# Reordering the layer-0 attention loop across engines and widening the score contraction to all 128 rows in layer 1

A Trainium2 kernel in raw Bass, reviewed for correctness before it was run.

## The reference

~~~python
import numpy as np
import jax
import jax.numpy as jnp
def _softmax(x, axis=-1):
    return jax.nn.softmax(x, axis=axis)
def _gelu(x):
    return jax.nn.gelu(x, approximate=True)
def _silu(x):
    return jax.nn.silu(x)
def _sigmoid(x):
    return jax.nn.sigmoid(x)
def _layernorm(x, axis=-1, eps=1e-05):
    m = jnp.mean(x, axis=axis, keepdims=True)
    v = jnp.var(x, axis=axis, keepdims=True)
    return (x - m) / jnp.sqrt(v + eps)
def _scatter_add(tgt, idx, src, axis=0):
    return tgt.at[idx].add(src)
def _segment_sum(src, seg, n):
    return jax.ops.segment_sum(src, seg, n)
kernel_name = 'mk_xattn_seq_d2_seqx_r8_a01c1d'
def setup_inputs(seed: int=0):
    np.random.seed(seed)
    _w = jnp.asarray
    def _rec_inputs():
        import jax
        import jax.numpy as jnp
        _rk = jax.random.key(seed)
        x = -0.0001661 + 0.9999 * jax.random.normal(jax.random.fold_in(_rk, 1), (2, 512, 128), jnp.float32)
        _lenS = 512 - jax.random.randint(jax.random.fold_in(_rk, 7), (2,), 0, max(1, 512 // 4) + 1, jnp.int32)
        _lenS2 = 154 - jax.random.randint(jax.random.fold_in(_rk, 8), (2,), 0, max(1, 154 // 4) + 1, jnp.int32)
        _ctx_768P = jax.random.normal(jax.random.fold_in(_rk, 11), (2, 16, 96), jnp.float32)
        _ctx_768c = jax.random.dirichlet(jax.random.fold_in(_rk, 511), 0.3 * jnp.ones((16,), jnp.float32), (2, 154))
        _ctx_768t = jnp.einsum('bsk,bkd->bsd', _ctx_768c, _ctx_768P)
        _ctx_768t = _ctx_768t * jax.lax.rsqrt(jnp.mean(jnp.square(_ctx_768t)) + 1e-12) * 0.953939
        ctx_768 = 8.47981e-05 + 1.00068 * (_ctx_768t + 0.3 * jax.random.normal(jax.random.fold_in(_rk, 611), (2, 154, 96), jnp.float32))
        return (x, ctx_768)
    x, ctx_768 = _rec_inputs()
    def _L0_xattn_setup():
        import jax, jax.numpy as jnp
        import numpy as np
        LATENT = 128
        TEXT = 96
        HEADS = 16
        HEAD_DIM = LATENT // HEADS
        SCALE = HEAD_DIM ** (-0.5)
        LN_EPS = 1e-05
        key = jax.random.key(seed)
        ks = jax.random.split(key, 16)
        B, Tx, Txf = (4, 512, 32)
        def lin(k, fan_in, fan_out):
            bound = 1.0 / np.sqrt(fan_in)
            kw, kb = jax.random.split(k)
            W = jax.random.uniform(kw, (fan_in, fan_out), jnp.float32, -bound, bound)
            b = jax.random.uniform(kb, (fan_out,), jnp.float32, -bound, bound)
            return (W, b)
        Wq, bq = lin(ks[0], LATENT, LATENT)
        Wk, bk = lin(ks[1], TEXT, LATENT)
        Wv, bv = lin(ks[2], TEXT, LATENT)
        Wo, bo = lin(ks[3], LATENT, LATENT)
        W1, b1 = lin(ks[4], LATENT, 4 * LATENT)
        W2, b2 = lin(ks[5], 4 * LATENT, LATENT)
        return {'x': jax.random.normal(ks[6], (B, Tx, LATENT), jnp.float32), 'xf': jax.random.normal(ks[7], (B, Txf, TEXT), jnp.float32), 'Wq': Wq, 'bq': bq, 'Wk': Wk, 'bk': bk, 'Wv': Wv, 'bv': bv, 'Wo': Wo, 'bo': bo, 'ln_g': jnp.ones((LATENT,), jnp.float32), 'ln_b': jnp.zeros((LATENT,), jnp.float32), 'W1': W1, 'b1': b1, 'W2': W2, 'b2': b2}
    _L0_xattn_all = _L0_xattn_setup()
    _L0_xattn_in = {k: v for k, v in _L0_xattn_all.items() if k in ('Wq', 'bq', 'Wk', 'bk', 'Wv', 'bv', 'Wo', 'bo', 'ln_g', 'ln_b', 'W1', 'b1', 'W2', 'b2')}
    del _L0_xattn_all
    def _L1_xattn_setup():
        import jax, jax.numpy as jnp
        import numpy as np
        HEADS = 16
        D_HEAD = 64
        EPS = 1e-05
        def _ln(x, g, b):
            m = jnp.mean(x, axis=-1, keepdims=True)
            v = jnp.var(x, axis=-1, keepdims=True)
            return (x - m) * jax.lax.rsqrt(v + EPS) * g + b
        def _attn(xq, xc, Wq, Wk, Wv, Wo, bo):
            B, N, _ = xq.shape
            S = xc.shape[1]
            q = (xq @ Wq).reshape(B, N, HEADS, D_HEAD)
            k = (xc @ Wk).reshape(B, S, HEADS, D_HEAD)
            v = (xc @ Wv).reshape(B, S, HEADS, D_HEAD)
            scale = D_HEAD ** (-0.5)
            scores = jnp.einsum('bnhd,bshd->bhns', q, k) * scale
            attn = jax.nn.softmax(scores, axis=-1)
            out = jnp.einsum('bhns,bshd->bnhd', attn, v).reshape(B, N, HEADS * D_HEAD)
            return out @ Wo + bo
        def _geglu_ff(x, Wp, bp, Wf, bf):
            h = x @ Wp + bp
            a, gate = jnp.split(h, 2, axis=-1)
            return a * jax.nn.gelu(gate, approximate=False) @ Wf + bf
        key = jax.random.key(seed)
        ks = jax.random.split(key, 16)
        dim, ctx, inner, ffin = (128, 96, HEADS * D_HEAD, 4 * 128)
        def w(k, i, o):
            return jax.random.normal(k, (i, o), jnp.float32) * i ** (-0.5)
        inp = {'x': jax.random.normal(ks[0], (4, 256, dim), jnp.float32), 'context': jax.random.normal(ks[1], (4, 77, ctx), jnp.float32), 'Wq1': w(ks[2], dim, inner), 'Wk1': w(ks[3], dim, inner), 'Wv1': w(ks[4], dim, inner), 'Wo1': w(ks[5], inner, dim), 'bo1': jnp.zeros((dim,), jnp.float32), 'Wq2': w(ks[6], dim, inner), 'Wk2': w(ks[7], ctx, inner), 'Wv2': w(ks[8], ctx, inner), 'Wo2': w(ks[9], inner, dim), 'bo2': jnp.zeros((dim,), jnp.float32), 'Wp': w(ks[10], dim, 2 * ffin), 'bp': jnp.zeros((2 * ffin,), jnp.float32), 'Wf': w(ks[11], ffin, dim), 'bf': jnp.zeros((dim,), jnp.float32), 'g1': jnp.ones((dim,), jnp.float32), 'b1': jnp.zeros((dim,), jnp.float32), 'g2': jnp.ones((dim,), jnp.float32), 'b2': jnp.zeros((dim,), jnp.float32), 'g3': jnp.ones((dim,), jnp.float32), 'b3': jnp.zeros((dim,), jnp.float32)}
        return inp
    _L1_xattn_all = _L1_xattn_setup()
    _L1_xattn_in = {k: v for k, v in _L1_xattn_all.items() if k in ('Wq1', 'Wk1', 'Wv1', 'Wo1', 'bo1', 'Wq2', 'Wk2', 'Wv2', 'Wo2', 'bo2', 'Wp', 'bp', 'Wf', 'bf', 'g1', 'b1', 'g2', 'b2', 'g3', 'b3')}
    del _L1_xattn_all
    return {'x': x, 'ctx_768': ctx_768, 'L0_xattn_Wq': _L0_xattn_in['Wq'], 'L0_xattn_bq': _L0_xattn_in['bq'], 'L0_xattn_Wk': _L0_xattn_in['Wk'], 'L0_xattn_bk': _L0_xattn_in['bk'], 'L0_xattn_Wv': _L0_xattn_in['Wv'], 'L0_xattn_bv': _L0_xattn_in['bv'], 'L0_xattn_Wo': _L0_xattn_in['Wo'], 'L0_xattn_bo': _L0_xattn_in['bo'], 'L0_xattn_ln_g': _L0_xattn_in['ln_g'], 'L0_xattn_ln_b': _L0_xattn_in['ln_b'], 'L0_xattn_W1': _L0_xattn_in['W1'], 'L0_xattn_b1': _L0_xattn_in['b1'], 'L0_xattn_W2': _L0_xattn_in['W2'], 'L0_xattn_b2': _L0_xattn_in['b2'], 'L1_xattn_Wq1': _L1_xattn_in['Wq1'], 'L1_xattn_Wk1': _L1_xattn_in['Wk1'], 'L1_xattn_Wv1': _L1_xattn_in['Wv1'], 'L1_xattn_Wo1': _L1_xattn_in['Wo1'], 'L1_xattn_bo1': _L1_xattn_in['bo1'], 'L1_xattn_Wq2': _L1_xattn_in['Wq2'], 'L1_xattn_Wk2': _L1_xattn_in['Wk2'], 'L1_xattn_Wv2': _L1_xattn_in['Wv2'], 'L1_xattn_Wo2': _L1_xattn_in['Wo2'], 'L1_xattn_bo2': _L1_xattn_in['bo2'], 'L1_xattn_Wp': _L1_xattn_in['Wp'], 'L1_xattn_bp': _L1_xattn_in['bp'], 'L1_xattn_Wf': _L1_xattn_in['Wf'], 'L1_xattn_bf': _L1_xattn_in['bf'], 'L1_xattn_g1': _L1_xattn_in['g1'], 'L1_xattn_b1': _L1_xattn_in['b1'], 'L1_xattn_g2': _L1_xattn_in['g2'], 'L1_xattn_b2': _L1_xattn_in['b2'], 'L1_xattn_g3': _L1_xattn_in['g3'], 'L1_xattn_b3': _L1_xattn_in['b3']}
def reference(x, ctx_768, L0_xattn_Wq, L0_xattn_bq, L0_xattn_Wk, L0_xattn_bk, L0_xattn_Wv, L0_xattn_bv, L0_xattn_Wo, L0_xattn_bo, L0_xattn_ln_g, L0_xattn_ln_b, L0_xattn_W1, L0_xattn_b1, L0_xattn_W2, L0_xattn_b2, L1_xattn_Wq1, L1_xattn_Wk1, L1_xattn_Wv1, L1_xattn_Wo1, L1_xattn_bo1, L1_xattn_Wq2, L1_xattn_Wk2, L1_xattn_Wv2, L1_xattn_Wo2, L1_xattn_bo2, L1_xattn_Wp, L1_xattn_bp, L1_xattn_Wf, L1_xattn_bf, L1_xattn_g1, L1_xattn_b1, L1_xattn_g2, L1_xattn_b2, L1_xattn_g3, L1_xattn_b3):
    import jax
    import jax.numpy as jnp
    def _L0_xattn_ref(x, xf, Wq, bq, Wk, bk, Wv, bv, Wo, bo, ln_g, ln_b, W1, b1, W2, b2):
        import jax, jax.numpy as jnp
        import numpy as np
        LATENT = 128
        TEXT = 96
        HEADS = 16
        HEAD_DIM = LATENT // HEADS
        SCALE = HEAD_DIM ** (-0.5)
        LN_EPS = 1e-05
        B, Tx, D = x.shape
        Txf = xf.shape[1]
        q = (x @ Wq + bq).reshape(B, Tx, HEADS, HEAD_DIM).transpose(0, 2, 1, 3)
        k = (xf @ Wk + bk).reshape(B, Txf, HEADS, HEAD_DIM).transpose(0, 2, 1, 3)
        v = (xf @ Wv + bv).reshape(B, Txf, HEADS, HEAD_DIM).transpose(0, 2, 1, 3)
        scores = jnp.einsum('bhqd,bhkd->bhqk', q * SCALE, k)
        probs = jax.nn.softmax(scores, axis=-1)
        attn = jnp.einsum('bhqk,bhkd->bhqd', probs, v)
        out = attn.transpose(0, 2, 1, 3).reshape(B, Tx, D)
        out = out @ Wo + bo
        mu = jnp.mean(out, axis=-1, keepdims=True)
        var = jnp.var(out, axis=-1, keepdims=True)
        h = (out - mu) * jax.lax.rsqrt(var + LN_EPS) * ln_g + ln_b
        h = jax.nn.gelu(h @ W1 + b1, approximate=False)
        ffn = h @ W2 + b2
        out = out + ffn
        return x + out
    def _L1_xattn_ref(x, context, Wq1, Wk1, Wv1, Wo1, bo1, Wq2, Wk2, Wv2, Wo2, bo2, Wp, bp, Wf, bf, g1, b1, g2, b2, g3, b3):
        import jax, jax.numpy as jnp
        import numpy as np
        HEADS = 16
        D_HEAD = 64
        EPS = 1e-05
        def _ln(x, g, b):
            m = jnp.mean(x, axis=-1, keepdims=True)
            v = jnp.var(x, axis=-1, keepdims=True)
            return (x - m) * jax.lax.rsqrt(v + EPS) * g + b
        def _attn(xq, xc, Wq, Wk, Wv, Wo, bo):
            B, N, _ = xq.shape
            S = xc.shape[1]
            q = (xq @ Wq).reshape(B, N, HEADS, D_HEAD)
            k = (xc @ Wk).reshape(B, S, HEADS, D_HEAD)
            v = (xc @ Wv).reshape(B, S, HEADS, D_HEAD)
            scale = D_HEAD ** (-0.5)
            scores = jnp.einsum('bnhd,bshd->bhns', q, k) * scale
            attn = jax.nn.softmax(scores, axis=-1)
            out = jnp.einsum('bhns,bshd->bnhd', attn, v).reshape(B, N, HEADS * D_HEAD)
            return out @ Wo + bo
        def _geglu_ff(x, Wp, bp, Wf, bf):
            h = x @ Wp + bp
            a, gate = jnp.split(h, 2, axis=-1)
            return a * jax.nn.gelu(gate, approximate=False) @ Wf + bf
        x = _attn(_ln(x, g1, b1), _ln(x, g1, b1), Wq1, Wk1, Wv1, Wo1, bo1) + x
        x = _attn(_ln(x, g2, b2), context, Wq2, Wk2, Wv2, Wo2, bo2) + x
        x = _geglu_ff(_ln(x, g3, b3), Wp, bp, Wf, bf) + x
        return x
    x = _L0_xattn_ref(x, ctx_768, L0_xattn_Wq, L0_xattn_bq, L0_xattn_Wk, L0_xattn_bk, L0_xattn_Wv, L0_xattn_bv, L0_xattn_Wo, L0_xattn_bo, L0_xattn_ln_g, L0_xattn_ln_b, L0_xattn_W1, L0_xattn_b1, L0_xattn_W2, L0_xattn_b2)
    x = _L1_xattn_ref(x, ctx_768, L1_xattn_Wq1, L1_xattn_Wk1, L1_xattn_Wv1, L1_xattn_Wo1, L1_xattn_bo1, L1_xattn_Wq2, L1_xattn_Wk2, L1_xattn_Wv2, L1_xattn_Wo2, L1_xattn_bo2, L1_xattn_Wp, L1_xattn_bp, L1_xattn_Wf, L1_xattn_bf, L1_xattn_g1, L1_xattn_b1, L1_xattn_g2, L1_xattn_b2, L1_xattn_g3, L1_xattn_b3)
    return x
_drawn_inputs = setup_inputs
def setup_inputs(seed=0):
    import zlib
    import numpy as np
    out = dict(_drawn_inputs(seed))
    spreads = {'L0_xattn_ln_g': (1.0, 0.2),
     'L0_xattn_ln_b': (0.0, 0.338),
     'L1_xattn_bo1': (0.0, 0.1),
     'L1_xattn_bo2': (0.0, 0.1),
     'L1_xattn_bp': (0.0, 0.1),
     'L1_xattn_bf': (0.0, 0.1),
     'L1_xattn_g1': (1.0, 0.2),
     'L1_xattn_b1': (0.0, 0.1),
     'L1_xattn_g2': (1.0, 0.2),
     'L1_xattn_b2': (0.0, 0.348),
     'L1_xattn_g3': (1.0, 0.2),
     'L1_xattn_b3': (0.0, 0.1)}
    factors = {'L0_xattn_bq': 8.0, 'L0_xattn_bk': 8.0, 'L0_xattn_b1': 2.734}
    for name, (base, spread) in spreads.items():
        noise = np.random.default_rng([zlib.crc32(name.encode()), seed]).standard_normal(out[name].shape)
        drawn = base * np.exp(spread * noise) if base else spread * noise
        out[name] = jnp.asarray(drawn.astype(out[name].dtype))
    for name, factor in factors.items():
        out[name] = (out[name] * factor).astype(out[name].dtype)
    return out
~~~

## The kernel before

This version passed the check below.

Parts that the change does not touch are left out, as marked.

~~~python
from contextlib import ExitStack
import concourse.bass as bass
from concourse import mybir
P = 128
D = 128
B = 2
N = 512
NT = B * N // P
TB = N // P
C = 96
S = 154
SC = S // 2
H = 16
HD0 = D // H
HD = 64
INNER = H * HD
FF = 4 * D
EPS = 1e-5
NPAIR = B * H // 2
PAIRS = H // 2
NQUAD = B * 4
F32 = mybir.dt.float32
F32R = mybir.dt.float32r
ALU = mybir.AluOpType
ACT = mybir.ActivationFunctionType
AX = mybir.AxisListType.X
COL = dict(bq0=0, bk0=4, nq0=8, nk0=9, ln_g=10, ln_b=11, b1=12, g1=16, c1=17, g2=18, c2=19, g3=20, c3=21, bp=22)
NCOL = 30
ROW = dict(bv0=0, bo0=1, b20=2, bo1=3, bo2=4, bf=5)
def build(nc, a, out):
    ctx = ExitStack()
    with ctx:
        def sb(name, shape, dt=F32):
            return ctx.enter_context(nc.sbuf_tensor(name, shape, dt))
        def sem(name):
            return ctx.enter_context(nc.semaphore(name))
        cols = sb("cols", [P, NCOL])
        rows = sb("rows", [P, len(ROW), D])
        ident = sb("ident", [P, P])
        ones = sb("ones", [P, HD])
        ctxT = sb("ctxT", [C, B * S])
        X = sb("X", [P, NT, D])
        O = sb("O", [P, NT, D])
        XC = sb("XC", [P, NT, D])
# ... lines 45 to 53 left out
        R = sb("R", [P, 3, 4, 2, N], F32R)
        PT = sb("PT", [P, 2, 8, N])
        V = sb("V", [P, NT, INNER])
        AT = sb("AT", [P, 8, B * N])
# ... lines 58 to 67 left out
        Rflat = R[:, :, :, :, :].rearrange("p a b c n -> p (a b c n)")
        Q0 = Rflat[:, 0:4 * B * N].rearrange("p (t n) -> p t n", t=4)
        K0 = Rflat[:, 4096:4096 + 4 * B * S].rearrange("p (t n) -> p t n", t=4)
        half0 = Rflat[:, 6144:8192].rearrange("p (u n) -> p u n", u=2)
        PTflat = PT[:, :, :, :].rearrange("p a b n -> p (a b n)")
        full0 = PTflat[:, 0:2048].rearrange("p (u n) -> p u n", u=2)
        Vflat = V[:, :, :].rearrange("p t n -> p (t n)")
        V0 = Vflat[0:SC, 0:2048].rearrange("p (c h e) -> p c h e", c=4, h=H)
        wq0 = Vflat[:, 2048:2560].rearrange("p (t n) -> p t n", t=4)
        wk0 = Vflat[0:C, 2560:3072].rearrange("p (t n) -> p t n", t=4)
        wo0 = Vflat[:, 3072:3584].rearrange("p (t n) -> p t n", t=4)
        wv0 = Vflat[0:C, 3584:3712]
        PT0 = PT[:, :, :, :].rearrange("p a (j c) n -> p a j c n", c=2)
        PT1 = PT[:, :, :, :].rearrange("p a (h c) n -> p a h c n", c=4)
        ST = [ctx.enter_context(nc.psum_tensor(f"ST{i}", [P, 2, N], F32)) for i in range(2)]
        PV = ctx.enter_context(nc.psum_tensor("PV", [P, N], F32))
        DEN = ctx.enter_context(nc.psum_tensor("DEN", [P, N], F32))
        M = [ctx.enter_context(nc.psum_tensor(f"M{i}", [P, N], F32)) for i in range(2)]
# ... lines 86 to 94 left out
        ones_set = sem("ones_set")
        kones_set = sem("kones_set")
        m_full = sem("m_full")
        m_free = sem("m_free")
        mrow0 = sem("mrow0")
        st0_done = sem("st0_done")
        exp0_done = sem("exp0_done")
        pv0_done = sem("pv0_done")
        rinv0_done = sem("rinv0_done")
        norm0_done = sem("norm0_done")
        class Phase:
            def __init__(self, name, rows_of_chunk, chunks):
                self.KC, self.NC = rows_of_chunk, chunks
                self.NK = rows_of_chunk * chunks
                self.units = chunks
# ... lines 110 to 121 left out
                self.norm = sem(f"{name}_norm")
                self.smax = 2 * TB if chunks == 4 else TB
        self_att = Phase("self", P, 4)
        cross_att = Phase("cross", SC, 2)
        o_done = [sem(f"o_done{i}") for i in range(3)]
        xc_done = [sem(f"xc_done{i}") for i in range(4)]
# ... lines 128 to 154 left out
        unit(("v0",), v0_ready, 1)
        for i in range(NQUAD):
            for j in range(4):
                unit(("s0", i, j), exp0_done, 4 * i + j + 1)
        def pair_units(ph):
            order = [("proj", 0), ("proj", 1)]
# ... lines 161 to 164 left out
            for key in order:
                if key[0] == "proj":
                    unit((ph.name,) + key, ph.lo, key[1] + 1)
                else:
                    unit((ph.name,) + key, ph.exp, key[1] * ph.units + key[2] + 1)
        unit(("o", 0), o_read[0], B)
# ... lines 171 to 175 left out
        for t in range(NT):
            unit(("v", 0, t), (va_done if t % 2 == 0 else vd_done)[0], t // 2 + 1)
        pair_units(self_att)
        for t in range(4):
            unit(("v", 1, t), (va_done if t % 2 == 0 else vd_done)[1], t // 2 + 1)
        unit(("o", 1), o_read[1], B)
        unit(("t", 2), xn_done[2], B)
# ... lines 183 to 196 left out
        def bank(key):
            return ST[place[key] % 2]
        def reg(i, kind):
            return R[:, i % 3, ("AQ", "BQ", "AK", "BK").index(kind)]
        block = ctx.enter_context(nc.Block())
        @block.sync
        def _(sp):
            def load(key, dst, src):
                sp.dma_start(dst, src).then_inc(ld[key], 16)
            load("xT", xnT[:, :], a["xT"])
            load("wq0", wq0, a["wq0"])
            load("cols", cols[:, :], a["cols"])
            load("ctxT", ctxT[:, :], a["ctxT"])
            load("wk0", wk0, a["wk0"])
            load("wv0", wv0, a["wv0"])
            load("rows", rows[:, :, :], a["rows"])
            load("ident", ident[:, :], a["ident"])
            load("wo0", wo0, a["wo0"])
            load("x", X[:, :, :], a["x"].rearrange("b (t p) d -> p (b t) d", p=P))
            load("w1", w1[:, :], a["w1"])
            load("w2", w2[:, :, :], a["w2"].rearrange("(m p) d -> p m d", p=P))
            load("wv1", Wv[:, :], a["wv1"])
            load("wq1", Wq[:, :], a["wq1"])
            load("wk1", Wk[:, :], a["wk1"])
            load("wo1", Wo[:, :, :], a["wo1"].rearrange("(j p) d -> p j d", p=P))
            load("wp", wp[:, :], a["wp"])
            load("wf", wf[:, :, :], a["wf"].rearrange("(m p) d -> p m d", p=P))
            for b in range(B):
                sp.wait_ge(m_free, turned["layer0", b])
                for part in range(2):
                    for g in range(4):
                        sp.dma_start(Q0[32 * g + 24 + part:32 * g + 25 + part, :, b * N:(b + 1) * N].bitcast(F32),
                                     mneg[4 * g:4 * g + 4, part, :].bitcast(F32)).then_inc(mrow0, 16)
            def maxima_rows(ph):
                for i in range(NPAIR):
                    sp.wait_ge(m_free, turned[ph.name, i])
                    if i >= 3:
                        sp.wait_ge(ph.st, ph.units * (i - 2))
                    for part in range(2):
                        sp.dma_start(reg(i, "BQ")[HD + part:HD + part + 1, :, :].bitcast(F32),
                                     mneg[0:2, part, :].bitcast(F32)).then_inc(ph.mrow, 16)
            maxima_rows(self_att)
            sp.wait_ge(self_att.proj, NPAIR)
            load("wv2", Wv[0:C, :], a["wv2"])
            load("wq2", Wq[:, :], a["wq2"])
            load("wk2", Wk[0:C, :], a["wk2"])
            sp.wait_ge(o_done[1], B)
            load("wo2", Wo[:, :, :], a["wo2"].rearrange("(j p) d -> p j d", p=P))
            maxima_rows(cross_att)
            y = out.rearrange("b (t p) d -> p b t d", p=P)
            for b in range(B):
                sp.wait_ge(y_done, b + 1)
                sp.dma_start(y[:, b], O[:, TB * b:TB * (b + 1), :]).then_inc(stored, 16)
            sp.wait_ge(stored, 16 * B)
        @block.gpsimd
        def _(pool):
            steps = [0]
            def link(ins):
                steps[0] += 1
                ins.then_inc(pool_step, 1)
                pool.wait_ge(pool_step, steps[0])
            pool.memset(ones[:, :], 1.0).then_inc(ones_set, 1)
            pool.memset(V0, 0.0).then_inc(v0_zero, 1)
            pool.wait_ge(pv0_done, NQUAD)
            for i in range(3):
                ins = pool.memset(reg(i, "BK")[HD:HD + 2, :, :].bitcast(F32), 1.0)
            ins.then_inc(kones_set, 1)
            def sums(ph):
                for i in range(NPAIR):
                    pool.wait_ge(ph.exp, ph.units * (i + 1))
                    if i >= 1:
                        pool.wait_ge(ph.den, i)
                    p = PT1[0:ph.KC, i % 2]
                    s = psums[0:ph.KC, :, :]
                    ins = pool.tensor_tensor(s, p[:, :, 0, :], p[:, :, 1, :], ALU.add)
                    for c in range(2, ph.NC):
                        link(ins)
                        ins = pool.tensor_tensor(s, s, p[:, :, c, :], ALU.add)
                    ins.then_inc(ph.sum, 1)
            sums(self_att)
            sums(cross_att)
        @block.scalar
        def _(act):
            steps = [0]
            def link(ins):
                steps[0] += 1
                ins.then_inc(act_step, 1)
                act.wait_ge(act_step, steps[0])
            exp_ln = "natural_log_exp_and_others"
            act.preload_act_table_set(exp_ln)
            for n in range(6):
                act.wait_ge(full_done, n + 1)
                if n >= 2:
                    act.wait_ge(split_done, n - 1)
                w = B * N if n < 4 else 2 * B * S
                act.activation(half0[:, n % 2, 0:w], full0[:, n % 2, 0:w], ACT.Copy).then_inc(half_done, 1)
            def copy_pv(pv, norm, k):
                act.wait_ge(pv, k + 1)
                if k >= 1:
                    act.wait_ge(norm, k)
                return act.activation(pvs[:, :], PV[:, :], ACT.Copy, scale=-1.0)
            def invert(done):
                link(act.activation(work[:, 0, :], DEN[:, :], ACT.Ln))
                act.activation(work[:, 1, :], work[:, 0, :], ACT.Exp, scale=-1.0).then_inc(done, 1)
            for i in range(NQUAD + 1):
                if i >= 1:
                    copy_pv(pv0_done, norm0_done, i - 1)
                    invert(rinv0_done)
                if i == NQUAD:
                    break
                for j in range(4):
                    act.wait_ge(st0_done, 4 * i + j + 1)
                    if i >= 2:
                        act.wait_ge(pv0_done, i - 1)
                    act.activation(PT0[0:SC, i % 2, j], bank(("s0", i, j))[0:SC, :, :], ACT.Exp).then_inc(exp0_done, 1)
            def gain_bias(n, g, c):
                for b in range(B):
                    act.wait_ge(var_done[n], b + 1)
                    link(act.activation(lnv[:, :, :], mv[:, :, 1:2], ACT.Ln))
                    act.activation(rstd[:, :, :], lnv[:, :, :], ACT.Exp, scale=-0.5).then_inc(rs_done[n], 1)
                    scale_features(n, g, c, b)
            def scale_features(n, g, c, b):
                act.wait_ge(t_done[n], b + 1)
                act.activation(xnT[:, b * N:(b + 1) * N], bank(("t", n))[:, b, :], ACT.Identity,
                               scale=cols[:, g:g + 1], bias=cols[:, c:c + 1]).then_inc(xn_done[n], 1)
            def values(n, tiles, r):
                for t in range(0, tiles, 2):
                    act.wait_ge(v_done[n], t + 1)
                    act.activation(V[0:r, t, :].rearrange("p (u n) -> p u n", u=2), bank(("v", n, t))[0:r],
                                   ACT.Copy).then_inc(va_done[n], 1)
            def halves(ph, i):
                act.wait_ge(ph.proj, i + 1)
                if i >= 3:
                    act.wait_ge(ph.st, ph.units * (i - 2))
                u = bank((ph.name, "proj", i))
                for kind, r0, src, w, scale in (("AQ", 0, 0, N, HD ** -0.5), ("AK", 0, 1, ph.NK, 1.0),
                                                ("BQ", 0, 0, N, HD ** -0.5), ("AK", HD, 1, ph.NK, 1.0)):
                    for h in range(2):
                        ins = act.activation(reg(i, kind)[r0:r0 + HD, h, 0:w], u[HD * h:HD * h + HD, src, 0:w],
                                             ACT.Copy, scale=scale)
                ins.then_inc(ph.hi, 1)
            def exponentials(ph, i):
                per = ph.units // 2
                for n in range(ph.units):
                    act.wait_ge(ph.st, ph.units * i + n + 1)
                    if i >= 2:
                        act.wait_ge(ph.pv, i - 1)
                        act.wait_ge(ph.sum, i - 1)
                    h, c = n // per, 2 * (n % per)
                    act.activation(PT1[0:ph.KC, i % 2, h, c:c + 2, :], bank((ph.name, "st", i, n))[0:ph.KC, :, :],
                                   ACT.Exp).then_inc(ph.exp, 1)
            def attention(ph):
                halves(ph, 0)
                halves(ph, 1)
                for i in range(NPAIR + 1):
                    if i + 2 < NPAIR:
                        halves(ph, i + 2)
                    if i >= 1:
                        copy_pv(ph.pv, ph.norm, i - 1).then_inc(ph.pvs, 1)
                    if i < NPAIR:
                        exponentials(ph, i)
                    if i >= 1:
                        act.wait_ge(ph.den, i)
                        invert(ph.rinv)
            gain_bias(0, COL["ln_g"], COL["ln_b"])
            for n in range(B * 2):
# ... lines 363 to 370 left out
            values(0, NT, P)
            act.wait_ge(kones_set, 1)
            attention(self_att)
            values(1, 4, SC)
            gain_bias(2, COL["g2"], COL["c2"])
            attention(cross_att)
# ... lines 377 to 385 left out
        def _(dve):
            steps, ring = [0], [0]
            def link(ins):
                steps[0] += 1
                ins.then_inc(dve_step, 1)
# ... lines 391 to 394 left out
            def full(n):
# ... lines 396 to 399 left out
                if n < 4:
                    dve.tensor_scalar(full0[:, n % 2, :], bank(("q0", n))[:, :, :].rearrange("p b n -> p (b n)"),
                                      cols[:, COL["bq0"] + n:COL["bq0"] + n + 1], HD0 ** -0.5,
                                      ALU.add, ALU.mult).then_inc(full_done, 1)
                else:
                    for u in range(2):
                        t = 2 * (n - 4) + u
# ... lines 407 to 409 left out
            def split(n):
                dve.wait_ge(half_done, n + 1)
                if n < 4:
                    w, dst, mask = B * N, Q0[:, n, :], COL["nq0"]
                else:
                    w, dst, mask = 2 * B * S, K0[:, 2 * (n - 4):2 * (n - 4) + 2, :].rearrange("p t n -> p (t n)"), COL["nk0"]
                dve.scalar_tensor_tensor(dst, half0[:, n % 2, 0:w].bitcast(F32), cols[:, mask:mask + 1],
                                         full0[:, n % 2, 0:w], ALU.mult, ALU.add).then_inc(split_done, 1)
# ... lines 418 to 423 left out
            dve.wait_ge(v0_zero, 1)
            dve.wait_ge(ld["rows"], 16)
            for c in range(4):
                ins = dve.tensor_tensor(V0[:, c, :, 0:HD0],
                                        bank(("v0",))[0:SC, 0, c * D:(c + 1) * D].rearrange("p (h e) -> p h e", h=H),
                                        row("bv0")[0:SC].rearrange("p (h e) -> p h e", h=H), ALU.add)
            ins.then_inc(v0_ready, 1)
            dve.wait_ge(ld["x"], 16)
            for t in range(NT):
                ins = dve.tensor_tensor(X[:, t, :], X[:, t, :], row("b20"), ALU.add)
            link(ins)
            def take():
                k = ring[0]
                ring[0] += 1
                dve.wait_ge(m_full, k + 1)
                return M[k % 2]
            def maxima0(b, qt):
                for hp in range(H // 2):
                    dve.tensor_reduce(mx0[:, b, qt, 2 * hp:2 * hp + 2],
                                      take()[:, 0:2 * S].rearrange("p (h k) -> p h k", h=2), AX,
                                      ALU.max).then_inc(m_free, 1)
            for qt in range(TB):
                maxima0(0, qt)
            def negated(n):
                m = take()
                link(dve.tensor_scalar(mneg[0:n, 0, :], m[0:n, :], -1.0, None, ALU.mult))
                dve.scalar_tensor_tensor(mneg[0:n, 1, :], m[0:n, :], -1.0, mneg[0:n, 0, :].bitcast(F32),
                                         ALU.mult, ALU.subtract).then_inc(m_free, 1)
            def divide(dst, done):
                dve.tensor_tensor(pvs[:, :], pvs[:, :], work[:, 1, :], ALU.mult)
                link(dve.tensor_tensor(work[:, 0, :], DEN[:, :], work[:, 1, :], ALU.mult))
                dve.scalar_tensor_tensor(dst, work[:, 0, :], -2.0, pvs[:, :], ALU.add, ALU.mult).then_inc(done, 1)
            negated(H)
            for i in range(NQUAD + 1):
                if i < TB:
                    maxima0(1, i)
                if i == 4:
                    dve.wait_ge(mrow0, 16 * 8)
                    negated(H)
                if i >= 1:
                    dve.wait_ge(rinv0_done, i)
                    b, t = (i - 1) // 4, (i - 1) % 4
                    divide(AT[:, 4 + t, b * N:(b + 1) * N], norm0_done)
            def layernorm(n, src, b):
                for t in range(TB):
                    ins = dve.bn_stats(st6[:, t, :], src[:, TB * b + t, :])
                link(ins)
                for t in range(TB):
                    ins = dve.bn_aggr(mv[:, t, :], st6[:, t, :])
                link(ins)
                v = mv[:, :, 1:2]
                dve.tensor_scalar(v, v, EPS, None, ALU.add).then_inc(var_done[n], 1)
                dve.wait_ge(rs_done[n], b + 1)
                link(dve.tensor_tensor(lnv[:, :, :], rstd[:, :, :], rstd[:, :, :], ALU.mult))
                link(dve.tensor_tensor(lnv[:, :, :], lnv[:, :, :], v, ALU.mult))
                link(dve.tensor_scalar(lnv[:, :, :], lnv[:, :, :], -0.5, 1.5, ALU.mult, ALU.add))
                link(dve.tensor_tensor(rstd[:, :, :], rstd[:, :, :], lnv[:, :, :], ALU.mult))
                for t in range(TB):
                    ins = dve.tensor_scalar(XC[:, TB * b + t, :], src[:, TB * b + t, :], mv[:, t, 0:1], rstd[:, t, 0:1],
                                            ALU.subtract, ALU.mult)
                ins.then_inc(xc_done[n], 1)
            def tiles(u, b):
                return bank(u)[:, b, :].rearrange("p (t d) -> p t d", t=TB)
            def add_row(dst, src, name, b):
                for t in range(TB):
                    ins = dve.tensor_tensor(dst[:, TB * b + t, :], src[:, t, :], row(name), ALU.add)
                return ins
            def half(b):
                return slice(TB * b, TB * (b + 1))
            for b in range(B):
                dve.wait_ge(o_done[0], b + 1)
                ins = add_row(O, tiles(("o", 0), b), "bo0", b)
                ins.then_inc(o_read[0], 1)
                dve.wait_ge(o_read[0], b + 1)
                layernorm(0, O, b)
            for b in range(B):
# ... lines 500 to 502 left out
                dve.wait_ge(w2_read, b + 1)
                link(dve.tensor_tensor(X[:, half(b), :], O[:, half(b), :], X[:, half(b), :], ALU.add))
                layernorm(1, X, b)
            def values(n, tiles_, r):
# ... lines 507 to 510 left out
            def trailing(ph, i):
                dve.wait_ge(ph.hi, i + 1)
                u = bank((ph.name, "proj", i))
                for h in range(2):
                    dve.scalar_tensor_tensor(reg(i, "AQ")[HD:2 * HD, h, :], u[HD * h:HD * h + HD, 0, :], HD ** -0.5,
                                             reg(i, "AQ")[0:HD, h, :].bitcast(F32), ALU.mult, ALU.subtract)
                    ins = dve.tensor_tensor(reg(i, "BK")[0:HD, h, 0:ph.NK], u[HD * h:HD * h + HD, 1, 0:ph.NK],
                                            reg(i, "AK")[0:HD, h, 0:ph.NK].bitcast(F32), ALU.subtract)
                ins.then_inc(ph.lo, 1)
            def maxima(ph, i):
                for n in range(ph.smax):
                    m = take()
                    if ph.NC == 4:
                        h, qt = n // TB, n % TB
                        ins = dve.tensor_reduce(mx[:, i % 2, qt, h:h + 1], m[:, :], AX, ALU.max)
                    else:
                        ins = dve.tensor_reduce(mx[:, i % 2, n, :], m[:, 0:2 * S].rearrange("p (h k) -> p h k", h=2),
                                                AX, ALU.max)
# ... lines 529 to 546 left out
            def residual(n, name, b):
# ... lines 548 to 550 left out
                dve.wait_ge(o_read[n], b + 1)
                link(dve.tensor_tensor(X[:, half(b), :], O[:, half(b), :], X[:, half(b), :], ALU.add))
                layernorm(n + 1, X, b)
            values(0, NT, P)
            attention(self_att)
            values(1, 4, SC)
            for b in range(B):
                residual(1, "bo1", b)
# ... lines 559 to 567 left out
            for b in range(B):
                dve.wait_ge(wf_done, b + 1)
                link(add_row(O, tiles(("wf",), b), "bf", b))
                dve.tensor_tensor(O[:, half(b), :], O[:, half(b), :], X[:, half(b), :], ALU.add).then_inc(y_done, 1)
        @block.tensor
        def _(pe):
            ring = [0]
            seen = set()
            def claim(key):
                k = place[key]
                if k >= 2:
# ... lines 579 to 592 left out
            for n in range(4):
                u = claim(("q0", n))
                for b in range(B):
                    ins = pe.matmul(u[:, b, :], wq0[:, n, :], xnT[:, b * N:(b + 1) * N], start=True, stop=True)
                ins.then_inc(q0_done, 1)
            loaded("ctxT", "wk0", "wv0")
            for n in range(4, 6):
                u = claim(("q0", n))
                for v in range(2):
                    ins = pe.matmul(u[:, v, 0:B * S], wk0[:, 2 * (n - 4) + v, :], ctxT[:, :], start=True, stop=True)
                ins.then_inc(q0_done, 1)
            u = claim(("v0",))
            for c in range(4):
                ins = pe.matmul(u[0:SC, 0, c * D:(c + 1) * D], ctxT[:, c * SC:(c + 1) * SC], wv0, start=True, stop=True)
            ins.then_inc(v0_done, 1)
            def scores_max0(b, qt):
                for hp in range(H // 2):
                    m = claim_m()
                    for v in range(2):
                        h = 2 * hp + v
                        g, t = h // 4, h % 4
                        q = slice(b * N + qt * P, b * N + (qt + 1) * P)
                        ins = pe.matmul(m[:, v * S:(v + 1) * S], Q0[32 * g:32 * g + 24, t, q],
                                        K0[32 * g:32 * g + 24, t, b * S:(b + 1) * S], start=True, stop=True)
                    ins.then_inc(m_full, 1)
            def turn_maxima(get, n):
                loaded("ident")
                waited = ring[0]
                m = claim_m()
                pe.wait_ge(m_free, waited)
                for qt in range(TB):
                    ins = pe.transpose(m[0:n, qt * P:(qt + 1) * P], get(qt), ident[:, :])
                ins.then_inc(m_full, 1)
            pe.wait_ge(split_done, 6)
            for qt in range(TB):
                scores_max0(0, qt)
            turn_maxima(lambda qt: mx0[:, 0, qt, :], H)
            for i in range(NQUAD + 1):
                if i < TB:
                    scores_max0(1, i)
                if i == 4:
                    turn_maxima(lambda qt: mx0[:, 1, qt, :], H)
                if i >= 1:
                    k = i - 1
                    pe.wait_ge(exp0_done, 4 * i)
                    if k == 0:
                        pe.wait_ge(v0_ready, 1)
                        pe.wait_ge(ones_set, 1)
                    else:
                        pe.wait_ge(norm0_done, k)
                    b, t = k // 4, k % 4
                    for c in range(2):
                        for j in range(4):
                            pe.matmul(PV[32 * j:32 * j + 32, :], V0[:, 2 * b + c, 4 * t + j, :], PT0[0:SC, k % 2, j, c, :],
                                      start=(c == 0), stop=(c == 1))
                    for c in range(2):
                        for j in range(4):
                            ins = pe.matmul(DEN[32 * j:32 * j + 32, :], ones[0:SC, 0:32], PT0[0:SC, k % 2, j, c, :],
                                            start=(c == 0), stop=(c == 1))
                    ins.then_inc(pv0_done, 1)
                if i < NQUAD:
                    b, g = i // 4, i % 4
                    pe.wait_ge(mrow0, 16 * 8 * (b + 1))
                    for j in range(4):
                        u = claim(("s0", i, j))
                        for c in range(2):
                            ins = pe.matmul(u[0:SC, c, :], K0[32 * g:32 * g + 26, j, b * S + c * SC:b * S + (c + 1) * SC],
                                            Q0[32 * g:32 * g + 26, j, b * N:(b + 1) * N], start=True, stop=True)
                        ins.then_inc(st0_done, 1)
            def project_out(key, done, act_tiles, w, n, ready):
                u = claim(key)
                for b in range(B):
                    pe.wait_ge(*ready(b))
                    for t in range(TB):
                        for m in range(n):
                            ins = pe.matmul(u[:, b, t * P:(t + 1) * P], act_tiles[:, m, (TB * b + t) * P:(TB * b + t + 1) * P],
                                            w[:, m, :], start=(m == 0), stop=(m == n - 1))
                    ins.then_inc(done, 1)
            def turn(n):
                u = claim(("t", n))
                for b in range(B):
                    pe.wait_ge(xc_done[n], b + 1)
                    for t in range(TB):
                        ins = pe.transpose(u[:, b, t * P:(t + 1) * P], XC[:, TB * b + t, :], ident[:, :])
                    ins.then_inc(t_done[n], 1)
            loaded("wo0")
            project_out(("o", 0), o_done[0], AT[:, 4:8, :], wo0, 4, lambda b: (norm0_done, 4 * (b + 1)))
            turn(0)
            loaded("w1", "w2")
            for n in range(B * 2):
                b = n // 2
                pe.wait_ge(xn_done[0], b + 1)
                u = claim(("w1", n))
                for mm in range(2):
                    m = 2 * (n % 2) + mm
                    ins = pe.matmul(u[:, mm, :], w1[:, m * P:(m + 1) * P], xnT[:, b * N:(b + 1) * N], start=True, stop=True)
                ins.then_inc(w1_done, 1)
            project_out(("w2",), w2_done, AT, w2, 4, lambda b: (gelu_done, 4 * (b + 1)))
            turn(1)
            def values(n, tiles, r, src, w, ready):
                for t in range(tiles):
                    ready(t)
                    u = claim(("v", n, t))
                    for v in range(2):
                        ins = pe.matmul(u[0:r, v, :], src[:, t * r:(t + 1) * r], w[:, v * N:(v + 1) * N], start=True, stop=True)
                    ins.then_inc(v_done[n], 1)
            def project(ph, i, wk, src):
                u = claim((ph.name, "proj", i))
                b, j = i // PAIRS, i % PAIRS
                pe.matmul(u[:, 0, :], Wq[:, j * P:(j + 1) * P], xnT[:, b * N:(b + 1) * N], start=True, stop=True)
                pe.matmul(u[:, 1, 0:ph.NK], wk[:, j * P:(j + 1) * P], src[:, b * ph.NK:(b + 1) * ph.NK],
                          start=True, stop=True).then_inc(ph.proj, 1)
            def scores_max(ph, i, n):
                m = claim_m()
                if n == 0:
                    pe.wait_ge(ph.lo, i + 1)
                heads = [(n // TB, 0)] if ph.NC == 4 else [(0, 0), (1, S)]
                for h, at in heads:
                    ins = pe.matmul(m[:, at:at + ph.NK], reg(i, "AQ")[:, h, (n % TB) * P:(n % TB + 1) * P],
                                    reg(i, "AK")[:, h, 0:ph.NK], start=True, stop=True)
                ins.then_inc(m_full, 1)
            def scores(ph, i):
                pe.wait_ge(ph.mrow, 32 * (i + 1))
                per = ph.units // 2
                for n in range(ph.units):
                    u = claim((ph.name, "st", i, n))
                    h = n // per
                    for v in range(2):
                        c = 2 * (n % per) + v
                        k = slice(c * ph.KC, (c + 1) * ph.KC)
                        pe.matmul(u[0:ph.KC, v, :], reg(i, "AK")[:, h, k], reg(i, "AQ")[:, h, :], start=True, stop=False)
                        ins = pe.matmul(u[0:ph.KC, v, :], reg(i, "BK")[0:HD + 2, h, k], reg(i, "BQ")[0:HD + 2, h, :],
                                        start=False, stop=True)
                    ins.then_inc(ph.st, 1)
            def attention(ph, wk, src):
                project(ph, 0, wk, src)
                project(ph, 1, wk, src)
                for n in range(ph.smax):
                    scores_max(ph, 0, n)
                for i in range(NPAIR + 1):
                    if i < NPAIR:
                        turn_maxima(lambda qt: mx[:, i % 2, qt, :], 2)
                    if i + 2 < NPAIR:
                        project(ph, i + 2, wk, src)
                    if i >= 1:
                        k = i - 1
                        pe.wait_ge(ph.exp, ph.units * i)
                        if k >= 1:
                            pe.wait_ge(ph.pvs, k)
                    for c in range(ph.NC):
                        if i >= 1:
                            b, j = k // PAIRS, k % PAIRS
                            for h in range(2):
                                ins = pe.matmul(PV[HD * h:HD * (h + 1), :],
                                                V[0:ph.KC, b * ph.NC + c, (2 * j + h) * HD:(2 * j + h + 1) * HD],
                                                PT1[0:ph.KC, k % 2, h, c, :], start=(c == 0), stop=(c == ph.NC - 1))
                            if c == ph.NC - 1:
                                ins.then_inc(ph.pv, 1)
                        if i + 1 < NPAIR:
                            for n in range(2):
                                scores_max(ph, i + 1, 2 * c + n)
                    if i < NPAIR:
                        scores(ph, i)
                    if i >= 1:
                        pe.wait_ge(ph.sum, i)
                        if i >= 2:
                            pe.wait_ge(ph.norm, i - 1)
                        for h in range(2):
                            ins = pe.matmul(DEN[HD * h:HD * (h + 1), :], ones[0:ph.KC, :], psums[0:ph.KC, h, :],
                                            start=True, stop=True)
                        ins.then_inc(ph.den, 1)
            loaded("wv1", "wq1", "wk1", "wo1")
            values(0, NT, P, xnT, Wv, lambda t: pe.wait_ge(xn_done[1], t // TB + 1))
            pe.wait_ge(kones_set, 1)
            pe.wait_ge(va_done[0], NT // 2)
            pe.wait_ge(vd_done[0], NT // 2)
            attention(self_att, Wk, xnT)
            loaded("wv2")
            values(1, 4, SC, ctxT, Wv[0:C, :], lambda t: None)
            project_out(("o", 1), o_done[1], AT, Wo, PAIRS, lambda b: (self_att.norm, PAIRS * (b + 1)))
            loaded("wq2", "wk2")
# ... lines 774 to 781 left out
            for n in range(B * 4):
                b, m = n // 4, n % 4
                pe.wait_ge(xn_done[3], b + 1)
                u = claim(("wp", n))
                pe.matmul(u[:, 0, :], wp[:, FF + m * P:FF + (m + 1) * P], xnT[:, b * N:(b + 1) * N], start=True, stop=True)
                pe.matmul(u[:, 1, :], wp[:, m * P:(m + 1) * P], xnT[:, b * N:(b + 1) * N],
                          start=True, stop=True).then_inc(wp_done, 1)
            project_out(("wf",), wf_done, AT, wf, 4, lambda b: (glu_done, 4 * (b + 1)))
def kernel(**inputs):
# ... lines 791 to 829 left out
    for name, array in arrays.items():
        array = np.ascontiguousarray(array)
        feed[f"in_{name}"] = array
        args[name] = nc.dram_tensor(f"in_{name}", array.shape, mybir.dt.from_np(array.dtype), kind="ExternalInput").ap()
    out = nc.dram_tensor("out_y", (B, N, D), F32, kind="ExternalOutput").ap()
# ... lines 835 to 838 left out
~~~

## The change

The layer-0 loop now issues the scores of quad i before the PV and denominator products of quad i-1, and ScalarE takes its exponentials before it evacuates the previous quad, so that TensorE and ScalarE overlap more. The second batch's maxima are turned and negated one trip earlier, so its bias rows are in place before trip 4 needs them. In layer 1 the second score matmul contracts all 128 rows of `BK` and `BQ`. GpSimd fills the unused rows with zeros beforehand, and the queue that writes the maxima rows waits for that fill.

~~~diff
--- before.py
+++ after.py
@@ -234,8 +234,9 @@
                         sp.wait_ge(ph.st, ph.units * (i - 2))
                     for part in range(2):
                         sp.dma_start(reg(i, "BQ")[HD + part:HD + part + 1, :, :].bitcast(F32),
                                      mneg[0:2, part, :].bitcast(F32)).then_inc(ph.mrow, 16)
+            sp.wait_ge(kones_set, 1)
             maxima_rows(self_att)
             sp.wait_ge(self_att.proj, NPAIR)
             load("wv2", Wv[0:C, :], a["wv2"])
             load("wq2", Wq[:, :], a["wq2"])
@@ -258,8 +259,10 @@
             pool.memset(ones[:, :], 1.0).then_inc(ones_set, 1)
             pool.memset(V0, 0.0).then_inc(v0_zero, 1)
             pool.wait_ge(pv0_done, NQUAD)
             for i in range(3):
+                pool.memset(reg(i, "BQ")[HD:P, :, :].bitcast(F32), 0.0)
+                link(pool.memset(reg(i, "BK")[HD:P, :, :].bitcast(F32), 0.0))
                 ins = pool.memset(reg(i, "BK")[HD:HD + 2, :, :].bitcast(F32), 1.0)
             ins.then_inc(kones_set, 1)
             def sums(ph):
                 for i in range(NPAIR):
@@ -298,18 +301,16 @@
             def invert(done):
                 link(act.activation(work[:, 0, :], DEN[:, :], ACT.Ln))
                 act.activation(work[:, 1, :], work[:, 0, :], ACT.Exp, scale=-1.0).then_inc(done, 1)
             for i in range(NQUAD + 1):
-                if i >= 1:
-                    copy_pv(pv0_done, norm0_done, i - 1)
-                    invert(rinv0_done)
-                if i == NQUAD:
-                    break
-                for j in range(4):
+                for j in range(4 if i < NQUAD else 0):
                     act.wait_ge(st0_done, 4 * i + j + 1)
                     if i >= 2:
                         act.wait_ge(pv0_done, i - 1)
                     act.activation(PT0[0:SC, i % 2, j], bank(("s0", i, j))[0:SC, :, :], ACT.Exp).then_inc(exp0_done, 1)
+                if i >= 1:
+                    copy_pv(pv0_done, norm0_done, i - 1)
+                    invert(rinv0_done)
             def gain_bias(n, g, c):
                 for b in range(B):
                     act.wait_ge(var_done[n], b + 1)
                     link(act.activation(lnv[:, :, :], mv[:, :, 1:2], ACT.Ln))
@@ -456,9 +457,9 @@
             negated(H)
             for i in range(NQUAD + 1):
                 if i < TB:
                     maxima0(1, i)
-                if i == 4:
+                if i == TB - 1:
                     dve.wait_ge(mrow0, 16 * 8)
                     negated(H)
                 if i >= 1:
                     dve.wait_ge(rinv0_done, i)
@@ -627,11 +628,20 @@
             for qt in range(TB):
                 scores_max0(0, qt)
             turn_maxima(lambda qt: mx0[:, 0, qt, :], H)
             for i in range(NQUAD + 1):
+                if i < NQUAD:
+                    b, g = i // 4, i % 4
+                    pe.wait_ge(mrow0, 16 * 8 * (b + 1))
+                    for j in range(4):
+                        u = claim(("s0", i, j))
+                        for c in range(2):
+                            ins = pe.matmul(u[0:SC, c, :], K0[32 * g:32 * g + 26, j, b * S + c * SC:b * S + (c + 1) * SC],
+                                            Q0[32 * g:32 * g + 26, j, b * N:(b + 1) * N], start=True, stop=True)
+                        ins.then_inc(st0_done, 1)
                 if i < TB:
                     scores_max0(1, i)
-                if i == 4:
+                if i == TB - 1:
                     turn_maxima(lambda qt: mx0[:, 1, qt, :], H)
                 if i >= 1:
                     k = i - 1
                     pe.wait_ge(exp0_done, 4 * i)
@@ -640,26 +650,14 @@
                         pe.wait_ge(ones_set, 1)
                     else:
                         pe.wait_ge(norm0_done, k)
                     b, t = k // 4, k % 4
-                    for c in range(2):
+                    for out_bank, c in ((PV, 0), (PV, 1), (DEN, 0), (DEN, 1)):
                         for j in range(4):
-                            pe.matmul(PV[32 * j:32 * j + 32, :], V0[:, 2 * b + c, 4 * t + j, :], PT0[0:SC, k % 2, j, c, :],
-                                      start=(c == 0), stop=(c == 1))
-                    for c in range(2):
-                        for j in range(4):
-                            ins = pe.matmul(DEN[32 * j:32 * j + 32, :], ones[0:SC, 0:32], PT0[0:SC, k % 2, j, c, :],
+                            w = V0[:, 2 * b + c, 4 * t + j, :] if out_bank is PV else ones[0:SC, 0:32]
+                            ins = pe.matmul(out_bank[32 * j:32 * j + 32, :], w, PT0[0:SC, k % 2, j, c, :],
                                             start=(c == 0), stop=(c == 1))
                     ins.then_inc(pv0_done, 1)
-                if i < NQUAD:
-                    b, g = i // 4, i % 4
-                    pe.wait_ge(mrow0, 16 * 8 * (b + 1))
-                    for j in range(4):
-                        u = claim(("s0", i, j))
-                        for c in range(2):
-                            ins = pe.matmul(u[0:SC, c, :], K0[32 * g:32 * g + 26, j, b * S + c * SC:b * S + (c + 1) * SC],
-                                            Q0[32 * g:32 * g + 26, j, b * N:(b + 1) * N], start=True, stop=True)
-                        ins.then_inc(st0_done, 1)
             def project_out(key, done, act_tiles, w, n, ready):
                 u = claim(key)
                 for b in range(B):
                     pe.wait_ge(*ready(b))
@@ -720,9 +718,9 @@
                     for v in range(2):
                         c = 2 * (n % per) + v
                         k = slice(c * ph.KC, (c + 1) * ph.KC)
                         pe.matmul(u[0:ph.KC, v, :], reg(i, "AK")[:, h, k], reg(i, "AQ")[:, h, :], start=True, stop=False)
-                        ins = pe.matmul(u[0:ph.KC, v, :], reg(i, "BK")[0:HD + 2, h, k], reg(i, "BQ")[0:HD + 2, h, :],
+                        ins = pe.matmul(u[0:ph.KC, v, :], reg(i, "BK")[:, h, k], reg(i, "BQ")[:, h, :],
                                         start=False, stop=True)
                     ins.then_inc(ph.st, 1)
             def attention(ph, wk, src):
                 project(ph, 0, wk, src)
~~~

## The check

The check is the build for the chip, then a run in the instruction-level simulator with its race detector on. The run must end, and the outputs must be finite and agree with the reference within bounds. The ways it can end:

A. it passes
B. a data race: two accesses to the same memory (SBUF, PSUM or DRAM) that nothing orders, a PSUM bank conflict among them
C. a semaphore race: a wait that different increments can meet, or an increment or clear that is not ordered with a wait and can change what the wait sees
D. deadlock or hang: instructions wait on each other for ever, whether the build finds the cycle, the simulator stops, or the run times out
E. NaN or inf turns up in an output or on the way
F. wrong values: finite, but they differ from the reference by more than the check allows
G. a read of memory that was never written or still holds another tile's data, or an access out of bounds
H. the build refuses the kernel: no space, an operand or instruction that the hardware rules do not allow, or a check of the builder such as low-precision accumulation
I. the chip stops the program with an error

## The review, before the run

**Order of the M ring.** The rings match only if TensorE and VectorE visit M in the same sequence. TensorE does 4×8 `scores_max0(0, ·)`, one turn (33), 8 on each of trips 0 to 3 (65), then the turn at `i == TB - 1`, after that trip's `scores_max0(1, 3)` (66). VectorE takes 32, `negated`, 4×8, then `negated` at `i == TB - 1`, after `maxima0(1, 3)`. The order is the same as before, so `turned["layer0", b]` stays valid.

**Deadlock in the layer-0 loop.**
- Trip 0: `s0` waits for `mrow0` 128. That needs only `m_free` 33, which VectorE reaches before its loop.
- Trip i: `s0(i,2)` needs the exponential of `s0(i,0)`. ScalarE reaches it after `copy_pv(i-2)`, which needs `pv0_done` i-1, issued by TensorE in trip i-1.
- Trip 3: the turn waits for `m_free` 65, so VectorE must first finish `divide` of quad 1. That needs `rinv0_done` 2, from ScalarE trip 2 and TensorE trip 2. Both are earlier.
- Trip 4: `s0` waits for `mrow0` 256. VectorE's `negated` precedes its wait on `rinv0_done` 3, so the sync queue gets `m_free` 66 without needing trip 4.
- Trip 8: no scores and no exponentials. `range(4 if i < NQUAD else 0)` replaces the break, and the last `copy_pv` still runs.

No cycle is left.

**mneg and Q0.** The second `negated(H)` waits for `mrow0` 16*8, so the eight first-batch DMAs have read `mneg`. Second-batch DMAs cannot start before `m_free` 66, so no other increment can meet the 128 waits. They write columns N to 2N of Q0. All b=0 scores, trip 3 included, precede the turn in TensorE order. `scores_max0` reads rows 0 to 23 of each group, not rows 24 and 25.

**PT0, PV, DEN, pvs, work.** Exponentials of quad i wait for `pv0_done` i-1, which frees slot i%2. TensorE rewrites PV and DEN after `norm0_done` k. `copy_pv` waits for norm k before rewriting `pvs`, and `work` follows it. The merged loop issues PV c=0, PV c=1, DEN c=0, DEN c=1, as before, with `start` on c=0 in each quadrant. The last instruction carrying `pv0_done` is still a DEN matmul.

**ST ring.** `s0` claims stay consecutive after `v0`, so `place` is unchanged.

**Zero rows: the place deserving least trust.** R holds Q0 (0–4095), K0 (4096–5327) and half0 (6144–8191). `BQ` of register 0 is 1024–2047, inside Q0. `BQ` of register 1 is 5120–6143 and touches the tail of K0. `BK` of register 1 is 7168–8191, the second half0 buffer. GpSimd waits for `pv0_done` 8, which follows every read of Q0 and K0 on TensorE; TensorE had waited for `split_done` 6, which closes half0. The fill covers rows 64 to 127 and all 1024 columns of each of the three registers, so no unwritten byte is read.

**Order of the fills.** The zero fill of `BK` is linked before the ones in rows 64 and 65. `BQ` carries no increment of its own, but `kones_set` sits on a later GpSimd instruction. The passing version relied on that same completion order for its first two fills. `pool_step` continues through `steps`, so the later links in `sums` still count correctly.

**Other writers of BQ and BK.** ScalarE and VectorE write rows 0 to 63 only. The DMAs write `BQ` rows 64 and 65, after the new `sp.wait_ge(kones_set, 1)`. That wait cannot hang, since the layer-0 `mrow0` DMAs precede it. TensorE waits for `kones_set` before `attention`. Rows 66 to 127 stay zero in both operands through cross attention, so the sum is unchanged.

**Build.** Both operands have 128 rows. The memsets use the existing `bitcast(F32)` form, starting at partition 64 with 64 partitions. The sections not shown could hide another alias of R, but none is visible.

Chances: A 92%, B 3%, C 1%, D 1.5%, E 0.5%, F 1%, G 0.5%, H 0.5%, I 0%.

Forecast: A

## The result

The version passed the check.

## Which parts matter

Each of these was run through the same check:

- the change without its part at lines 262 to 262 (from `ins = pool.memset(reg(i, "BK")[HD:HD + 2, :, :].bitcast(F32), 1.0)`) of the kernel before: read memory that it had not written, or went out of bounds ("RuntimeError: Attempt to read data for sbuf tensor R (id: 23) accessed memory that's partially uninitialized")
- the change without its part at lines 631 to 633 (from `if i < TB:`) of the kernel before: deadlocked ("DeadlockException: Deadlock detected! / simulate(): machine quiescent with 40 timeline(s) still parked — deadlock: /   core 0 I-1698: parked on SemWait { wait: SyncWait { sync_type: semaphore, id: 137, ant_name: Some("rinv0_done"), wait_mode: sem_ge_imm, wait_value: Some(1), wait_reg: None }, receive_overhead_ns: 7 }")
- the change without its part at lines 644 to 724 (from `for c in range(2):`) of the kernel before: failed with a data race ("PsumBankConflict: PSUM bank conflict (core 0): PE WRITE(ST1) and the earlier Activation READ(ST1) both use PSUM bank 2, partitions 0-31, and nothing orders them: the earlier instruction is Activation instruction #9 and engine PE is only synchronized with Activation instructions through #8. Two engines may not access one 2048-byte PSUM bank within the same 32-partition quadrant at the same time, reads included and whether or not their bytes overlap (here partitions 0-76 on Activation and 0-76 on PE): the bank is one single-ported RAM per partition and the")

## Why

**The result.** The version passed. Three runs with a part left out failed, and two of them revert more than one idea at once.

**Zero rows in R.** `reg(i, "BK")[:, h, k]` and `reg(i, "BQ")[:, h, :]` now contract 128 rows. VectorE and ScalarE write only rows 0 to 63 of these two, and the DMAs write rows 64 and 65 of `BQ`.

The fills `reg(i, "BQ")[HD:P, :, :]` and `reg(i, "BK")[HD:P, :, :]` supply the rest. Leaving them out gave "accessed memory that's partially uninitialized". The layout agrees: columns 5328 to 6143 of R, in `BQ` of register 1, lie between `K0` and `half0`, and register 2 starts at column 8192, past `half0`, so no layer-0 view shown covers either. The message does not name the register. In register 0 those rows would hold old Q0 data, so the products would be wrong rather than unwritten (not run).

Zeros in both operands add nothing. The `link` orders the `BK` zero fill before the ones in rows 64 and 65. Reversed, those ones would be lost and the maxima not subtracted (not run).

**Order of fill and readers.** GpSimd waits for `pv0_done` 8, which follows every layer-0 read of Q0 and K0. TensorE waits for `kones_set` before `attention`.

The new `sp.wait_ge(kones_set, 1)` guards the DMAs into `BQ`. By reading, those DMAs also wait for `m_free` counts that come only after TensorE has passed its own `kones_set` wait. Whether the check passes without the new line was not run.

**Scores ahead of PV on TensorE.** In trip 1, TensorE claims `("s0", 1, 2)` before it issues PV of quad 0. That claim needs the exponential of `("s0", 1, 0)`. ScalarE now runs that exponential before `copy_pv`.

Had ScalarE kept its old order, it would sit in `copy_pv` waiting for `pv0_done` 1. TensorE issues that later in the same trip, behind the claim, so both would stop (not run).

**The earlier turn.** In trip 4 the scores wait for `mrow0` 256. Those DMAs need `m_free` 66, which VectorE gives after the second turn. TensorE now issues the turn in trip 3, ahead of that wait. Left in trip 4 behind the scores, TensorE would wait for its own later instruction (not run alone).

VectorE's move to `i == TB - 1` looks different. At trip 4 its `take()` would still be number 66, and its divide in trip 3 needs only trip-3 work. By reading, that half serves overlap and not correctness (not run).

**What the other two runs show.** Without the part at 631 to 633, the new scores are absent while the old ones stay deleted, so none are issued. ScalarE then never gets `st0_done` 1, and VectorE parks on `rinv0_done` 1, as printed. The moved turn was reverted too, but the missing scores already explain the stop.

Without the part at 644 to 724, both score blocks are present. The second claims the same unit again, and its place in the ring names only older work to wait for. TensorE rewrites ST1 beside an unordered Activation read, which is the printed conflict. That run also undid the merged PV loop and the 128-row contraction, so it says nothing about either.

**Unchanged order.** The merged loop keeps PV c=0, PV c=1, DEN c=0, DEN c=1, with `start` on c=0 and `pv0_done` on the last DEN matmul. Exponentials of quad i still wait for `pv0_done` i-1 before reusing slot i%2.

**Not settled.** Neither the loop order on each engine nor the link between the fills was tested alone.

## On a chip

The Trainium skill's page "ScalarE: Activation LUTs" gives exp a budget of 400 ULP, and measures up to 165 on inputs in [1,2). Whether the reordering gains time on a chip rests on nothing shown.

## The review in hindsight

The forecast was A and the result is A. Two steps carried it. One was the trip-by-trip deadlock trace, above all "Trip 4: `s0` waits for `mrow0` 256. VectorE's `negated` precedes its wait on `rinv0_done` 3". The other was the count of filled rows: "The fill covers rows 64 to 127 and all 1024 columns of each of the three registers". The run without the fills confirms that the second was the right place to distrust.

One gap is real but changed nothing. The review checked the final order on each engine, yet did not say which moves depend on one another. ScalarE's new order is needed by TensorE's new order, and TensorE's earlier turn by its earlier scores, while VectorE's earlier `negated` appears optional. It also credited `sp.wait_ge(kones_set, 1)` with the ordering of the DMAs without noting that TensorE's wait on `kones_set` already stands upstream of them.

## What to carry to other kernels

When a contraction is widened to unused rows, check in every register of the ring that both operands are written there, with zeros in at least one and finite values in the other; here leaving the fills out stopped the run on an uninitialised read. When a block of matmuls moves within a loop, check that it is issued exactly once: issuing it nowhere deadlocked, and issuing it twice raced on a PSUM bank. A run with a part left out tests everything in that part together, so read which lines it reverts before drawing a conclusion from it.
